# A change to a kernel

A Trainium2 kernel in Tile. Each change is traced through the code before it is run; then its result is given, and at the end why.

## The inputs

The reference program's inputs, by name, type and shape:

~~~text
x: float32 [8192, 32]
src: int32 [262144]
dst: int32 [262144]
edge_attr_32: float32 [262144, 32]
edge_attr_4: float32 [262144, 4]
edge_type_64: int32 [262144]
edge_weight: float32 [262144]
L0_gnn_weight: float32 [64, 32, 32]
L3_gnn_W1: float32 [32, 64]
L3_gnn_b1: float32 [64]
L3_gnn_W2: float32 [64, 256]
L3_gnn_b2: float32 [256]
L3_gnn_si_w0: float32 [8, 8]
L3_gnn_si_w1: float32 [8, 8]
~~~

## The kernel

This version passes the check below. Parts that the changes do not touch are left out, as marked.

~~~python
from contextlib import ExitStack
import numpy as np
import concourse.bacc as bacc
import concourse.bass as bass
import concourse.tile as tile
from concourse import mybir
from concourse._compat import with_exitstack
from concourse.bass_utils import run_bass_kernel_spmd
from concourse.masks import make_identity
FP = mybir.dt.float32
BF = mybir.dt.bfloat16
I32 = mybir.dt.int32
AF = mybir.ActivationFunctionType
OP = mybir.AluOpType
AX = mybir.AxisListType
PSUM = bass.MemoryType.PSUM
DRAM = bass.MemoryType.DRAM
P = 128
N = 8192
E = 262144
D = 32
R = 64
NB = N // P
# ... lines 24 to 27 left out
TT = E // P
GT = 8
GG = TT // GT
WS = N // GG
WT = 32
LC = 8
NC = E // P
TG = 4
# ... lines 36 to 38 left out
NG = NSLOT // GE
SG = 8
NSG = NG // SG
ST = SG * TG
NT = NSLOT // P
W = 40
BC = 16
CH = 64
CC = 512
NCC = P * D // CC
class Flow:
    def __init__(self, tc, engine, name):
        self.e, self.n, self.seen = engine, 0, {}
        self.sem = tc.alloc_semaphore(f"{name}_done")
    def after(self, *marks):
        for sem, n in filter(None, marks):
            if self.seen.get(id(sem), 0) < n:
                self.e.wait_ge(sem, n)
                self.seen[id(sem)] = n
        return self.e
    def mark(self, ins):
        ins.then_inc(self.sem, 1)
        self.n += 1
        self.seen_self = self.n
        return (self.sem, self.n)
class Landing:
    def __init__(self, tc, name):
        self.sem, self.n = tc.alloc_semaphore(name), 0
    def add(self, ins):
        ins.then_inc(self.sem, 16)
        self.n += 16
# ... lines 70 to 75 stand in the diff
    dram = ctx.enter_context(tc.tile_pool(name="fdram", bufs=1, space=DRAM))
    const = ctx.enter_context(tc.tile_pool(name="fconst", bufs=1))
# ... lines 78 to 123 stand in the diff
                v = v.rearrange("p (a b c) -> p a b c", b=shape[1], c=shape[2])
            elif len(shape) == 4:
                v = v.rearrange("p (a b c d) -> p a b c d", b=shape[1], c=shape[2], d=shape[3])
# ... lines 127 to 179 stand in the diff
                    c = (2 * k + h) * 512
# ... lines 181 to 234 stand in the diff
            lo, hi = 0, LC
            while 4 * (d0 + lo) + j < 0:
                lo += 1
            while 4 * (d0 + hi - 1) + j >= GG:
                hi -= 1
# ... lines 240 to 336 stand in the diff
    hs = cut(3, 512)
    si_s, sis = cut(P), cut(P)
    z = cut(NB, D)
    zx = cut(2, P)
    ef = cut(3, 2, 512)
    sh = cut(3, WT, 4)
    a0 = cut(2, WT, 16)
    vs = cut(WT, 8, 3)
    a1 = cut(WT, 8)
    vm = cut(2, WT, 3, 8)
    MW = 344
    NP, NO = 5, 5
    p = cut(NP, 4, MW)
    pr = cut(2, 4, 64)
    red = cut(2, 4, 8)
    oh = cut(NO, 4, P)
    r1 = cut(24)
    S.after(*free)
    V.after(*free)
    c_ld = Landing(tc, "ld_c")
    for q in range(4):
        c_ld.add(S.e.dma_start(w1_s[q * D:(q + 1) * D, :], w1))
    c_ld.add(S.e.dma_start(b1_s[0:64], b1))
    c_ld.add(S.e.dma_start(w2_s[0:65], w2))
    zm = V.mark(V.e.memset(si_s, 0.0))
    for k in range(3):
        hm = V.mark(V.e.memset(hs[64:65, k], 1.0))
    S.after(zm)
    for q in range(4):
        c_in = c_ld.add(S.e.dma_start(si_s[q * D:(q + 1) * D, q * D:(q + 1) * D], si))
    e_ld = [Landing(tc, f"ld_ef{k}") for k in range(3)]
# ... lines 368 to 374 stand in the diff
        S.after(ef_free[k], sh_free[k])
        e_in = e_ld[k].add(S.e.dma_start(ef[:, k], a["ea32"][:, 2 * s:2 * s + 2, :]))
        s_in = s_ld[k].add(S.e.dma_start(sh[:, k].rearrange("p t c -> p (t c)"),
# ... lines 378 to 384 stand in the diff
        u = s % 2
        V.after(b["s"])
        sm = V.mark(V.e.tensor_scalar(shv, shv, ALPHA, None, op0=OP.mult))
        V.after(landed, sm)
        xv = xg[:, k]
        v = xv[:, :, 8:].rearrange("p t (i m) -> p t i m", m=3)
        vmk = V.mark(V.e.tensor_tensor(vs, v, shv[:, :, None, 1:4].to_broadcast([P, WT, 8, 3]), op=OP.mult))
        V.e.tensor_tensor(a0[:, u, :, 0:8], xv[:, :, 0:8], shv[:, :, 0:1].to_broadcast([P, WT, 8]), op=OP.mult)
        V.e.tensor_tensor(vm[:, u].rearrange("p t m i -> p t i m"), v,
                          shv[:, :, None, 0:1].to_broadcast([P, WT, 8, 3]), op=OP.mult)
        V.after(vmk)
        rm = V.mark(V.e.tensor_reduce(a1, vs, AX.X, OP.add))
        V.after(rm)
        b["f"] = V.mark(V.e.tensor_scalar(a0[:, u, :, 8:16], a1, float(C110), None, op0=OP.mult))
    V.after(c_in)
    V.after(V.mark(V.e.tensor_scalar(sis, si_s, float(SI), None, op0=OP.mult)))
# ... lines 401 to 407 stand in the diff
    for j in range(NB // 4):
        xv = x_b[:, 4 * j:4 * j + 4, :].rearrange("p d f -> p (d f)")
        u = j % 2
        PE.after(zf[u])
        tm = PE.mark(PE.e.transpose(bank[:, 3 + u, 0:P], xv, ident))
        A.after(tm)
        am = A.mark(A.e.activation(zx[:, u], bank[:, 3 + u, 0:P], AF.Copy))
        PE.after(am, sv)
        pm = PE.mark(PE.e.matmul(bank[:, 5 + u, 0:P], zx[:, u], sis, start=True, stop=True))
        V.after(pm)
        zf[u] = zm = V.mark(V.e.tensor_add(z[:, 4 * j:4 * j + 4, :].rearrange("p d f -> p (d f)"),
                                           bank[:, 5 + u, 0:P], xv))
    PE.after(*zf)
    A.after(c_in, hm)
    h_free = zm
    w_free = [zm, zm]
    agg_free = [zm, zm]
    quad = {}
    w_mark = {}
    nxt = [0]
    done = 0
# ... lines 429 to 432 left out
    def hidden(q):
# ... lines 434 to 436 left out
        pm = PE.mark(PE.e.matmul(bank[0:64, 2, :], w1_s[r * D:(r + 1) * D, :],
# ... lines 438 to 445 left out
    for q in range(NQ + 4):
        if q + 1 < NQ:
            hidden(q + 1)
        if q < NQ:
            k, wp = w_bank()
            PE.after(quad[q]["h"], w_free[k])
            for t in range(4):
                ins = PE.e.matmul(wp[:, t, :], hs[0:65, q % 3, t * P:(t + 1) * P], w2_s[0:65], start=True, stop=True)
# ... lines 454 to 456 left out
        if 0 <= c < NQ:
            g = c // 2
            PE.after(quad[c + 2]["v"], agg_free[g % 2] if c % 2 == 0 else None)
            for t in range(4):
                ins = PE.e.matmul(bank[:, g % 2, 0:MW], oh[:, c % NO, t, :], p[:, c % NP, t, :],
                                  start=(c % 2 == 0 and t == 0), stop=(c % 2 == 1 and t == 3))
            quad[c]["a"] = PE.mark(ins)
        prev = (V.sem, V.n)
# ... lines 465 to 471 left out
        ins = None
        if 0 <= q - 2 < NQ:
            c = q - 2
            ins = V.e.tensor_tensor(p[:, c % NP, :, 320:344].rearrange("p t (o m) -> p t o m", m=3),
# ... lines 476 to 478 left out
        if 0 <= q - 1 < NQ:
            ins = V.e.tensor_reduce(red[:, (q - 1) % 2], pr[:, (q - 1) % 2].rearrange("p t (o i) -> p t o i", i=8),
                                    AX.X, OP.add)
        if q < NQ:
# ... lines 483 to 497 left out
            ins = one_hot(oh[:, q % NO], 4 * q, 4)
        if ins is not None:
# ... lines 500 to 504 left out
                if q % 8 == 7:
                    taken[batch[s]["xg"]] = d
            if 0 <= q - 2 < NQ and (q - 2) % 8 == 7:
                s = (q - 2) // 8
                sh_free[s % 3] = d
                if s + 3 < NS:
                    fetch(s + 3)
        c = q - 3
        if 0 <= c < NQ and c % 2 == 1:
            g = c // 2
            V.after(quad[c]["a"])
            V.e.tensor_reduce(win[:, g, 0:8], bank[:, g % 2, 0:128].rearrange("p (o k) -> p o k", k=16), AX.X, OP.add)
            rm = V.mark(V.e.tensor_reduce(r1, bank[:, g % 2, 128:320].rearrange("p (mo i) -> p mo i", i=8), AX.X, OP.add))
            V.after(rm)
            gm = V.mark(V.e.tensor_tensor(win[:, g, 8:].rearrange("p (o m) -> p o m", m=3),
                                          bank[:, g % 2, 320:344].rearrange("p (o m) -> p o m", m=3),
                                          r1.rearrange("p (m o) -> p o m", o=8), op=OP.add))
# ... lines 522 to 528 stand in the diff
    nc = tc.nc
    V, A, G, T = nc.vector, nc.scalar, nc.gpsimd, nc.tensor
    dram = ctx.enter_context(tc.tile_pool(name="dram", bufs=1, space=DRAM))
    const = ctx.enter_context(tc.tile_pool(name="const", bufs=1))
    recs = dram.tile([NSLOT, W], FP, name="recs")
    ytab = dram.tile([N * R, D], FP, name="ytab")
    xtabs = [dram.tile([N, D], FP, name=f"xtab{i}") for i in range(3)]
    parts = [dram.tile([NG, P, D], FP, name=f"parts{i}") for i in range(4)]
    ident = const.tile([P, P], FP, name="ident")
    make_identity(nc, ident)
    iota_n = const.tile([P, P], FP, name="iota_n")
    G.iota(iota_n, pattern=[[1, P]], base=0, channel_multiplier=0, allow_small_or_imprecise_dtypes=True)
    iota_p = const.tile([P, 1], FP, name="iota_p")
    G.iota(iota_p, pattern=[[0, 1]], base=0, channel_multiplier=1, allow_small_or_imprecise_dtypes=True)
    eps = const.tile([P, 1], FP, name="eps")
    V.memset(eps, EPS)
    ones_f = const.tile([P, P], FP, name="ones_f")
    V.memset(ones_f, 1.0)
    gsel = const.tile([P, 5, NB], FP, name="gsel")
    with ExitStack() as ph:
        big = ph.enter_context(tc.tile_pool(name="big", bufs=1))
        wk = ph.enter_context(tc.tile_pool(name="wk", bufs=2))
        rp = ph.enter_context(tc.tile_pool(name="rp", bufs=3))
        ps = ph.enter_context(tc.tile_pool(name="ps", bufs=1, space=PSUM))
# ... lines 553 to 561 left out
        V.tensor_scalar(bk_i, dst_i, 7, None, op0=OP.arith_shift_right)
        bk = big.tile([P, NC], BF, name="bk")
        V.tensor_copy(bk, bk_i)
        lo_i = big.tile([P, NC], I32, name="lo_i")
        V.tensor_scalar(lo_i, dst_i, 127, None, op0=OP.bitwise_and)
# ... lines 567 to 570 left out
        upper = big.tile([P, P], FP, name="upper")
        V.tensor_scalar(upper, iota_n, iota_p, None, op0=OP.is_gt)
# ... lines 573 to 585 left out
        T.matmul(nb_ps, cnt, ones_f, start=True, stop=True)
# ... lines 587 to 596 left out
        G.iota(gid, pattern=[[P, 5]], base=0, channel_multiplier=1, allow_small_or_imprecise_dtypes=True)
# ... lines 598 to 609 left out
        half = big.tile([P, NB, 2], FP, name="half")
        G.iota(half, pattern=[[2, NB], [0, 2]], base=0, channel_multiplier=0, allow_small_or_imprecise_dtypes=True)
        par_i = big.tile([P, 1], I32, name="par_i")
        G.iota(par_i, pattern=[[0, 1]], base=0, channel_multiplier=1)
        par_j = big.tile([P, 1], I32, name="par_j")
        V.tensor_scalar(par_j, par_i, 1, None, op0=OP.bitwise_and)
# ... lines 616 to 622 left out
        T.matmul(pre_ps, m2, pn, start=True, stop=True)
        pre = big.tile([P, 2], FP, name="pre")
# ... lines 625 to 635 left out
        V.tensor_scalar(s_(4), s_(3), float(GE), s_(2), op0=OP.mult, op1=OP.add)
# ... lines 637 to 640 left out
        G.iota(jv, pattern=[[1, half_ge]], base=0, channel_multiplier=0, allow_small_or_imprecise_dtypes=True)
        V.tensor_scalar(s_(7), par, float(half_ge), None, op0=OP.mult)
        jw = big.tile([P, half_ge], FP, name="jw")
        V.tensor_scalar(jw, jv, s_(7), None, op0=OP.add)
        used = big.tile([P, half_ge], FP, name="used")
        V.tensor_scalar(used, jw, s_(1), s_(6), op0=OP.is_lt, op1=OP.mult)
        ppos = big.tile([P, half_ge], I32, name="ppos")
        V.scalar_tensor_tensor(ppos, jw, s_(5), used, op0=OP.add, op1=OP.add)
# ... lines 649 to 657 left out
        G.iota(iota_b, pattern=[[1, NB], [0, BC]], base=0, channel_multiplier=0, allow_small_or_imprecise_dtypes=True)
        before = big.tile([P, BC, BC], BF, name="before")
        V.tensor_tensor(before, iota_n[:, :BC, None].to_broadcast([P, BC, BC]),
                        iota_n[:, None, :BC].to_broadcast([P, BC, BC]), op=OP.is_gt)
        w0_s = big.tile([D, R * D], FP, name="w0_s")
# ... lines 663 to 668 left out
            xT = wk.tile([D, P], FP, name="xT")
            A.activation(xT, tp, AF.Copy)
            yp = ps.tile([P, R * D], FP, name="py")
            for k in range(4):
                T.matmul(yp[:, k * 512:(k + 1) * 512], xT, w0_s[:, k * 512:(k + 1) * 512], start=True, stop=True)
            ys = wk.tile([P, R * D], FP, name="ys")
# ... lines 675 to 677 left out
        V.tensor_scalar(run, gstart, float(GE), None, op0=OP.mult)
# ... lines 679 to 686 left out
            rec = rp.tile([P, CH, W], FP, name="rec")
# ... lines 688 to 705 left out
                oh = wk.tile([P, NB, BC], BF, name="oh")
# ... lines 707 to 710 left out
                pp = ps.tile([P, 2, NB], FP, name="pp", bufs=2)
                T.matmul(pp[:, 0], upper_b, s, start=True, stop=True)
                T.matmul(pp[:, 1], ones_b, s, start=True, stop=True)
                base = wk.tile([P, NB], FP, name="base")
# ... lines 715 to 729 left out
    keep = ctx.enter_context(tc.tile_pool(name="keep", bufs=1))
# ... lines 731 to 736 left out
        G.indirect_dma_start(out=dest, out_offset=None, in_=table,
                             in_offset=bass.IndirectOffsetOnAxis(ap=idx, axis=0))
    def layer(l, table, x_in, x_out):
        with ExitStack() as ph:
            sb = ph.enter_context(tc.tile_pool(name=f"sb{l}", bufs=2))
            pst = ph.enter_context(tc.tile_pool(name=f"ps{l}", bufs=1, space=PSUM))
# ... lines 743 to 764 left out
                idx = sb.tile([P, ST], I32, name="idx", bufs=3)
                V.tensor_copy(idx, meta[:, ts, 1 if l == 0 else 0])
                xg = sb.tile([P, ST, D], FP, name="xg", bufs=3)
# ... lines 768 to 770 left out
                    msg = sb.tile([P, ST, D], FP, name="msg")
# ... lines 772 to 778 left out
                    oh = sb.tile([P, TG, P], FP, name="oh", bufs=4)
# ... lines 780 to 787 left out
        with ExitStack() as ph:
            sb = ph.enter_context(tc.tile_pool(name=f"ln{l}", bufs=2))
            pst = ph.enter_context(tc.tile_pool(name=f"lnps{l}", bufs=2, space=PSUM))
# ... lines 791 to 804 left out
                acc = pst.tile([NB, CC], FP, name="acc")
# ... lines 806 to 824 left out
                yc = sb.tile([NB, nn, D], FP, name="yc")
                V.tensor_sub(yc, y, st[:, 1, :, None].to_broadcast([NB, nn, D]))
                sq = sb.tile([NB, nn, D], FP, name="sq")
# ... lines 828 to 836 left out
    def edge_products(sb, pst, g, rc, xg, w1_s, b1_s, w2_s, hts):
# ... lines 838 to 847 left out
        vm = sb.tile([P, ST, 3, 8], FP, name="vm")
        V.tensor_tensor(vm.rearrange("p t m i -> p t (m i)").rearrange("p t (m i) -> p t i m", i=8), v,
                        sh[:, :, None, 0:1].to_broadcast([P, ST, 8, 3]), op=OP.mult)
        msg = sb.tile([P, ST, D], FP, name="msg")
# ... lines 852 to 892 left out
def gnn_kernel(ctx: ExitStack, tc, x, src, dst, ea32, ea4, et, ew, w0, w1, b1, w2, si, laid, out):
    nc = tc.nc
    keep = ctx.enter_context(tc.tile_pool(name="result", bufs=1))
    res, bad = in_order(tc, x, laid, w0, w1, b1, w2, si, keep)
    n_bad = nc.values_load(bad[0:1, 0:1], min_val=0, max_val=P)
    with tc.If(n_bad == 0) as fits:
        nc.sync.dma_start(out.rearrange("(d p) f -> p d f", p=P), res)
    with fits.Else():
        any_order(tc, x, src, dst, ea32, ea4, et, ew, w0, w1, b1, w2, si, out)
def kernel(**inputs):
    g = {k: np.asarray(v) for k, v in inputs.items()}
    w0 = g["L0_gnn_weight"].transpose(1, 0, 2).reshape(D, R * D)
    w2 = np.concatenate([g["L3_gnn_W2"], g["L3_gnn_b2"][None]]).reshape(65, 4, 8, 8)
    w2 = np.concatenate([
        w2[:, [0, 3]].transpose(0, 3, 1, 2).reshape(65, 128),
        w2[:, 1].transpose(0, 2, 1).reshape(65, 64),
        w2[:, 2].transpose(0, 2, 1).reshape(65, 64)], axis=1)
    si = np.zeros((D, D), g["L3_gnn_si_w0"].dtype)
    si[:8, :8] = g["L3_gnn_si_w0"]
    for m in range(3):
        si[8 + m::3, 8 + m::3] = g["L3_gnn_si_w1"]
    arrays = {
        "x": g["x"], "src": g["src"], "dst": g["dst"], "ea32": g["edge_attr_32"], "ea4": g["edge_attr_4"],
# ... lines 916 to 922 stand in the diff
    laid = {f"laid_{k}": np.ascontiguousarray(v) for k, v in laid.items()}
    nc = bacc.Bacc("TRN2", target_bir_lowering=False, num_devices=1)
    args = [nc.dram_tensor(k, v.shape, mybir.dt.from_np(v.dtype), kind="ExternalInput").ap()
            for k, v in arrays.items()]
    more = {k[5:]: nc.dram_tensor(k, v.shape, mybir.dt.from_np(v.dtype), kind="ExternalInput").ap()
            for k, v in laid.items()}
    out = nc.dram_tensor("out_x", (N, D), FP, kind="ExternalOutput").ap()
    with tile.TileContext(nc) as tc:
        gnn_kernel(tc, *args, more, out)
    r = run_bass_kernel_spmd(nc, [arrays | laid], core_ids=[0])
    return r.results[0]["out_x"]
~~~

## The check

Each version is built for the chip and then run in the instruction-level simulator with its race detector on. The run must end, and the outputs must be finite and agree with the reference within bounds. A version can fail by a data race, a semaphore race, a deadlock, NaN or inf, wrong values, a read of memory that it has not written, or a refusal by the build. The simulator fills memory that was never written with NaN and refuses most reads of bytes that still belong to an earlier tile. Tile gives a tile its slot at its first write; tiles of one tag take their slots in the order in which the code first writes them, while other ready work may be reordered; a deadlock over slots is found when the kernel is built.

## Change 1, to the kernel above

~~~diff
--- before.py
+++ after.py
@@ -70,6 +70,10 @@
         return (self.sem, self.n)
     def mark(self):
         return (self.sem, self.n)
+MS = 64
+NU = N // 8
+CB = 256
+AW = 41200
 @with_exitstack
 def in_order(ctx: ExitStack, tc, x, a, w0, w1, b1, w2, si, keep):
     nc = tc.nc
@@ -78,46 +82,50 @@
     pool = ctx.enter_context(tc.tile_pool(name="fps", bufs=1, space=PSUM))
     m = {}
     m["ytab"] = dram.tile([N * R, D], FP, name="fytab")
-    m["xtabs"] = [dram.tile([N, D], FP, name=f"fxtab{i}") for i in range(3)]
+    m["xtab"] = dram.tile([N, D], FP, name="fxtab")
+    m["hist"] = dram.tile([8, GG + 4, 16], FP, name="fhist")
+    m["amat"] = dram.tile([P, NU * 512], FP, name="famat")
+    m["cmat"] = dram.tile([P, NU * 512], BF, name="fcmat")
     def sb(name, shape, dt=FP):
         m[name] = const.tile(shape, dt, name="f_" + name)
-    for name in ("x_a", "x_b"):
-        sb(name, [P, NB, D])
-    for name, dt in (("src", I32), ("row", I32), ("rel", FP), ("ew", FP)):
+    sb("x_b", [P, NB, D])
+    for name, dt in (("src", I32), ("row", I32), ("rel", FP)):
         sb(name, [P, TT], dt)
     sb("ident", [P, P])
     sb("shift", [P, 10 * WS])
     sb("iota_s", [P, P])
-    sb("eps", [P, 1])
-    sb("ones", [P, 1])
-    sb("ok", [P, 4])
-    sb("win", [P, GG, D])
-    sb("xg", [P, 4, WT, D])
+    sb("stack", [P, D])
+    sb("small", [P, 8])
     sb("lnf", [P, 3, LC * D])
     sb("lns", [P, 4, LC])
-    sb("arena", [P, 24 * 1024 - 512])
+    sb("arena", [P, AW])
     m["bank"] = pool.tile([P, 8, 512], FP, name="bank")
-    res = keep.tile([P, NB, D], FP, name="res")
+    res = keep.tile([P, NB, D], FP, name="x_a")
+    m["x_a"] = res
     bad = keep.tile([1, 1], I32, name="bad")
     with tc.tile_critical():
-        raw_layers(tc, x, a, w0, w1, b1, w2, si, m, res, bad)
+        raw_layers(tc, x, a, w0, w1, b1, w2, si, m, bad)
     return res, bad
-def raw_layers(tc, x, a, w0, w1, b1, w2, si, m, res, bad):
+def raw_layers(tc, x, a, w0, w1, b1, w2, si, m, bad):
     nc = tc.nc
     PE, V, A, G, S = (Flow(tc, e, n) for e, n in ((nc.tensor, "pe"), (nc.vector, "dve"), (nc.scalar, "act"),
                                                   (nc.gpsimd, "pool"), (nc.sync, "sp")))
     bank, arena = m["bank"], m["arena"]
-    x_a, x_b, src, row, rel, ew = (m[k] for k in ("x_a", "x_b", "src", "row", "rel", "ew"))
-    ident, shift, eps, ok, win, xg = (m[k] for k in ("ident", "shift", "eps", "ok", "win", "xg"))
-    ytab, xtabs = m["ytab"], m["xtabs"]
+    x_a, x_b, src, row, rel = (m[k] for k in ("x_a", "x_b", "src", "row", "rel"))
+    ident, shift, stack, small = (m[k] for k in ("ident", "shift", "stack", "small"))
+    iota_s = m["iota_s"]
+    ytab, xtab, hist, amat, cmat = (m[k] for k in ("ytab", "xtab", "hist", "amat", "cmat"))
     class Carve:
-        def __init__(self):
-            self.at = 0
-        def __call__(self, *shape, parts=P):
+        def __init__(self, at=0):
+            self.at = at
+        def __call__(self, *shape, dt=FP, parts=P):
             n = int(np.prod(shape))
-            v = arena[:parts, self.at:self.at + n]
-            self.at += n
-            assert self.at <= arena.shape[1], self.at
+            words = n if dt != BF else n // 2
+            v = arena[:parts, self.at:self.at + words]
+            if dt != FP:
+                v = v.bitcast(dt)
+            self.at += words
+            assert self.at <= AW, self.at
             if len(shape) == 2:
                 v = v.rearrange("p (a b) -> p a b", b=shape[1])
             elif len(shape) == 3:
@@ -127,53 +135,105 @@
             return v
     def load(q, sem, dest, source):
         return Landing(tc, sem).add(q.e.dma_start(dest, source))
+    def now(f):
+        return (f.sem, f.n)
+    def own(f, ins):
+        mk = f.mark(ins)
+        f.after(mk)
+        return mk
+    cut = Carve()
+    meta_l = cut(P, 32, dt=BF)
+    meta_k = cut(P, 32, dt=BF)
+    meta_w = cut(P, 32)
+    oh_l = cut(2, 16, P)
+    oh_k = cut(2, 16, 2, 64)
+    st_a = cut(2, 4, 2, 256)
+    st_c = cut(2, 4, 2, 256, dt=BF)
+    xg = cut(4, WT, D)
+    oh = cut(2, 16, P)
+    win = cut(GG, D)
+    end0 = cut.at
+    cut = Carve(8192)
+    rg = cut(64, MS, 3)
+    rgi = rg.rearrange("p a b c -> p (a b c)").bitcast(I32).rearrange("p (a b c) -> p a b c", b=MS, c=3)
+    oh_hi = Carve(8192)(512, 8, dt=BF)
+    oh_lo = Carve(8192 + 2048)(512, 16, dt=BF)
+    c8 = Carve(8192 + 2048 + 4096)(GG, 16, parts=8)
+    dg = Carve(8192 + 2048 + 4096 + 4096)
+    dg4, pre, idx = dg(4, 64), dg(2, 64), dg(64, dt=I32)
+    cut = Carve(8192 + 12288)
+    ys = cut(6, R * D)
+    xT = cut(NB // 4, P)
+    w0_s = cut(R * D)
+    digits = x_b.rearrange("p d f -> p (d f)")
+    hi_b = digits[:, 0:TT // 2].bitcast(BF)
+    lo_b = digits[:, TT // 2:TT].bitcast(BF)
+    tmp = Carve(end0)
+    iota = bank[:, 7, 0:P]
+    w_ps = bank[:, 7, P:P + 384]
     x_in = load(S, "ld_x", x_a, x.rearrange("(d p) f -> p d f", p=P))
-    cut = Carve()
-    w0_s = cut(R * D)
-    xT = cut(NB // 4, P)
-    ys = cut(2, 4, R * D)
-    tmp = [m["xg"].rearrange("p k t f -> p (k t f)")[:, k * TT:(k + 1) * TT].bitcast(I32) for k in range(2)]
-    base = m["win"].rearrange("p g f -> p (g f)")[:, 0:TT].rearrange("p (g t) -> p g t", t=GT)
     w_ld = Landing(tc, "ld_w0")
     for q in range(4):
         w_in = w_ld.add(A.e.dma_start(w0_s[q * D:(q + 1) * D, :], w0))
-    et_in = load(S, "ld_et", tmp[0], a["et"])
+    dsti = rel.bitcast(I32)
+    dst_in = load(S, "ld_dst", dsti, a["dst"])
+    row_in = load(S, "ld_et", row, a["et"])
     src_in = load(A, "ld_src", src, a["src"])
-    dst_in = load(S, "ld_dst", tmp[1], a["dst"])
-    ew_in = load(A, "ld_ew", ew, a["ew"])
-    iota = bank[:, 7, 0:P]
-    ids = m["shift"][:, 96:96 + P]
+    nxt = Carve(8192)(TT, dt=I32)
+    nxt_in = load(A, "ld_nxt", nxt, a["nxt"])
+    ids = shift[:, 96:96 + P]
     z0 = V.mark(V.e.memset(shift, 0.0))
-    g0 = G.mark(G.e.iota(m["iota_s"], pattern=[[1, P]], base=0, channel_multiplier=0,
+    g0 = G.mark(G.e.iota(iota_s, pattern=[[1, P]], base=0, channel_multiplier=0,
                          allow_small_or_imprecise_dtypes=True))
-    G.mark(G.e.memset(ident, 0.0))
-    G.after((G.sem, G.n))
+    own(G, G.e.memset(ident, 0.0))
     g1 = G.mark(G.e.affine_select(out=ident, in_=ident, compare_op=OP.not_equal, fill=1.0, base=0,
                                   pattern=[[-1, P]], channel_multiplier=1))
-    g2 = G.mark(G.e.iota(base, pattern=[[WS, GG], [0, GT]], base=-WS, channel_multiplier=0,
-                         allow_small_or_imprecise_dtypes=True))
+    base = Carve(8192 + 2048)(GG, GT, dt=I32)
+    g2 = G.mark(G.e.iota(base, pattern=[[WS, GG], [0, GT]], base=-WS, channel_multiplier=0))
+    upper = Carve(8192 + 4096)(P)
+    own(G, G.e.memset(upper, 1.0))
+    g3 = G.mark(G.e.affine_select(out=upper, in_=upper, compare_op=OP.is_gt, fill=0.0, base=0,
+                                  pattern=[[1, P]], channel_multiplier=-1))
+    eps, ok = small[:, 0:1], small[:, 2:6]
     V.e.memset(eps, EPS)
-    V.e.memset(m["ones"], 1.0)
+    V.e.memset(small[:, 1:2], 1.0)
     V.after(g0)
-    V.e.tensor_copy(iota, m["iota_s"])
+    V.e.tensor_copy(iota, iota_s)
     V.after(g1, z0)
-    v_id = V.mark(V.e.tensor_copy(ids, ident))
+    V.e.tensor_copy(ids, ident)
+    for q in range(4):
+        V.e.tensor_copy(stack[q * D:(q + 1) * D, :], ident[q * D:(q + 1) * D, q * D:(q + 1) * D])
+    v_id = V.mark(V.e.memset(small[:, 6:8], 0.0))
     PE.after(x_in, g1)
     half = {}
     for j in range(NB // 4):
-        b = 6 + j % 2 if j % 2 == 0 else 5
+        b = 5 + j % 2
         PE.after(half.get(b))
         tm = PE.mark(PE.e.transpose(bank[:, b, 0:P], x_a[:, 4 * j:4 * j + 4, :].rearrange("p d f -> p (d f)"), ident))
         V.after(tm)
         half[b] = V.mark(V.e.tensor_copy(xT[:, j, :], bank[:, b, 0:P]))
-    xt_done = half[5]
-    y_ld = [[Landing(tc, f"st_y{k}{q}") for q in range(4)] for k in range(2)]
+    V.after(src_in, row_in)
+    r0 = own(V, V.e.scalar_tensor_tensor(row, src, float(R), row, op0=OP.mult, op1=OP.add))
+    V.after(dst_in, nxt_in, g2)
+    own(V, V.e.tensor_tensor(nxt, dsti, nxt, op=OP.is_gt))
+    V.e.tensor_reduce(ok[:, 2:3], nxt, AX.X, OP.max)
+    own(V, V.e.tensor_tensor(dsti, dsti, base.rearrange("p g t -> p (g t)"), op=OP.subtract))
+    own(V, V.e.tensor_scalar(nxt, dsti, 4, None, op0=OP.arith_shift_right))
+    own(V, V.e.tensor_scalar(base.rearrange("p g t -> p (g t)"), dsti, 15, None, op0=OP.bitwise_and))
+    V.e.tensor_copy(hi_b, nxt)
+    V.e.tensor_copy(lo_b, base.rearrange("p g t -> p (g t)"))
+    own(V, V.e.tensor_copy(rel, dsti))
+    V.e.tensor_reduce(ok[:, 0:1], rel, AX.X, OP.max)
+    own(V, V.e.tensor_reduce(ok[:, 1:2], rel, AX.X, OP.min))
+    y_ld = [Landing(tc, f"st_y{k}") for k in range(6)]
     PE.after(w_in, half[6], half[5])
     freed = [None] * 3
     n = 0
     for j in range(NB // 4):
-        for k in range(2):
-            for q in range(4):
+        for q in range(4):
+            u = (4 * j + q) % 6
+            ld = y_ld[u]
+            for k in range(2):
                 yp = bank[:, 2 * (n % 3):2 * (n % 3) + 2, :]
                 PE.after(freed[n % 3])
                 for h in range(2):
@@ -181,54 +241,62 @@
                     ins = PE.e.matmul(yp[:, h], xT[q * D:(q + 1) * D, j, :], w0_s[q * D:(q + 1) * D, c:c + 512],
                                       start=True, stop=True)
                 pm = PE.mark(ins)
-                o = ys[:, j % 2, q, k * 1024:(k + 1) * 1024]
-                yf = yp.rearrange("p h c -> p (h c)")
-                ld = y_ld[j % 2][q]
-                if q % 2:
-                    V.after(pm, ld.mark() if j > 1 else None)
-                    done = V.mark(V.e.tensor_copy(o, yf))
-                else:
-                    A.after(pm, ld.mark() if j > 1 else None)
-                    done = A.mark(A.e.activation(o, yf, AF.Copy))
+                Q = V if q % 2 else A
+                Q.after(pm, ld.mark() if ld.n else None)
+                o, yf = ys[:, u, k * 1024:(k + 1) * 1024], yp.rearrange("p h c -> p (h c)")
+                done = Q.mark(Q.e.tensor_copy(o, yf) if q % 2 else Q.e.activation(o, yf, AF.Copy))
                 freed[n % 3] = done
                 n += 1
-                if k == 1:
-                    d = 4 * j + q
-                    Q = S if q % 2 else A
-                    Q.after(done)
-                    ld.add(Q.e.dma_start(ytab[d * P * R:(d + 1) * P * R, :].rearrange("(p r) f -> p (r f)", p=P),
-                                         ys[:, j % 2, q, :]))
-    y_done = [ld.mark() for lds in y_ld for ld in lds]
-    V.after(src_in, et_in, dst_in, g2)
-    r0 = V.mark(V.e.scalar_tensor_tensor(row, src, float(R), tmp[0], op0=OP.mult, op1=OP.add))
-    V.after(V.mark(V.e.tensor_copy(rel, tmp[1])))
-    V.after(V.mark(V.e.tensor_sub(rel, rel, base.rearrange("p g t -> p (g t)"))))
-    V.e.tensor_reduce(ok[:, 0:1], rel, AX.X, OP.max)
-    V.after(V.mark(V.e.tensor_reduce(ok[:, 1:2], rel, AX.X, OP.min)))
-    V.after(V.mark(V.e.tensor_scalar(ok[:, 2:3], ok[:, 0:1], float(P - 1), None, op0=OP.is_gt)))
-    om = V.mark(V.e.tensor_scalar(ok[:, 3:4], ok[:, 1:2], 0.0, ok[:, 2:3], op0=OP.is_lt, op1=OP.max))
-    PE.after(om, *freed)
-    pm = PE.mark(PE.e.matmul(bank[0:1, 0, 0:1], ok[:, 3:4], m["ones"], start=True, stop=True))
-    V.after(pm)
-    setup = V.mark(V.e.tensor_copy(bad, bank[0:1, 0, 0:1]))
-    A.after(setup)
+            d = 4 * j + q
+            Q = S if q % 2 else A
+            Q.after(done)
+            ld.add(Q.e.dma_start(ytab[d * P * R:(d + 1) * P * R, :].rearrange("(p r) f -> p (r f)", p=P), ys[:, u, :]))
+    y_done = [ld.mark() for ld in y_ld]
     g_ld = [Landing(tc, f"gath{k}") for k in range(4)]
     state = {"n": 0}
     taken = [None] * 4
-    def gathers(table, idx, s):
+    def indirect(dest, table, ix):
+        return G.e.indirect_dma_start(out=dest, out_offset=None, in_=table,
+                                      in_offset=bass.IndirectOffsetOnAxis(ap=ix, axis=0))
+    def gathers(table, ix, s):
         k = state["n"] % 4
         state["n"] += 1
         G.after(taken[k])
         for t in range(WT):
-            G.e.indirect_dma_start(out=xg[:, k, t, :], out_offset=None, in_=table[:, :],
-                                   in_offset=bass.IndirectOffsetOnAxis(ap=idx[:, s * WT + t:s * WT + t + 1], axis=0)
-                                   ).then_inc(g_ld[k].sem, 16)
+            indirect(xg[:, k, t, :], table[:, :], ix[:, s * WT + t:s * WT + t + 1]).then_inc(g_ld[k].sem, 16)
         g_ld[k].n += 16 * WT
         return k, g_ld[k].mark()
     lnf, lns = m["lnf"], m["lns"]
-    x_st = [Landing(tc, f"st_x{l}") for l in range(3)]
+    x_st = Landing(tc, "st_x")
     ln_last = [None]
-    def normalize(l, c, acc, acc_free, wins, x_in, x_out):
+    def normalize(l, c, acc, pm, x_in, x_out, x3=None):
+        ds = slice(c * LC, (c + 1) * LC)
+        y, yc, sq = (lnf[:, k].rearrange("p (d f) -> p d f", f=D) for k in range(3))
+        V.after(pm, ln_last[0])
+        read = own(V, V.e.tensor_add(y, acc.rearrange("p (d f) -> p d f", f=D), x_in[:, ds, :]))
+        own(V, V.e.tensor_reduce(lns[:, 0], y, AX.X, OP.add))
+        own(V, V.e.tensor_scalar(lns[:, 1], lns[:, 0], 1.0 / D, None, op0=OP.mult))
+        vm = V.mark(V.e.tensor_sub(yc, y, lns[:, 1, :, None].to_broadcast([P, LC, D])))
+        A.after(vm)
+        V.after(A.mark(A.e.activation(sq, yc, AF.Square)))
+        A.after(V.mark(V.e.tensor_reduce(lns[:, 2], sq, AX.X, OP.add)))
+        V.after(A.mark(A.e.activation(lns[:, 0], lns[:, 2], AF.Sqrt, bias=eps, scale=1.0 / D)))
+        own(V, V.e.reciprocal(lns[:, 3], lns[:, 0]))
+        xo = x_out[:, ds, :]
+        ln_last[0] = V.mark(V.e.tensor_tensor(xo, yc, lns[:, 3, :, None].to_broadcast([P, LC, D]), op=OP.mult))
+        if x3 is not None:
+            r1, r2 = y, sq
+            V.after(ln_last[0])
+            own(V, V.e.tensor_copy(x3[:, ds, 0:D], xo))
+            own(V, V.e.tensor_sub(r1, xo, x3[:, ds, 0:D]))
+            own(V, V.e.tensor_copy(x3[:, ds, D:2 * D], r1))
+            own(V, V.e.tensor_sub(r2, r1, x3[:, ds, D:2 * D]))
+            ln_last[0] = V.mark(V.e.tensor_copy(x3[:, ds, 2 * D:], r2))
+        if l == 2:
+            S.after(ln_last[0])
+            x_st.add(S.e.dma_start(xtab.rearrange("(d p) f -> p d f", p=P)[:, ds, :], xo))
+        return read
+    def windows(c, acc, free):
         d0 = c * LC
         todo = []
         for j in [0, 1, 2, 3, -2, -1, 4]:
@@ -240,97 +308,288 @@
             if lo < hi:
                 todo.append((j, lo, hi))
         wv = win.rearrange("p (d j) f -> p d j f", j=4)
-        PE.after(acc_free, wins)
+        PE.after(*free)
         for n, (j, lo, hi) in enumerate(todo):
             g0 = 4 * (d0 + lo) + j
             ins = PE.e.matmul(acc[:, lo * D:hi * D].rearrange("p (d f) -> p d f", f=D),
                               shift[:, P - WS * j:2 * P - WS * j], wv[:, g0 // 4:g0 // 4 + hi - lo, g0 % 4, :],
                               start=(n == 0), stop=(n == len(todo) - 1))
-        pm = PE.mark(ins)
-        ds = slice(d0, d0 + LC)
-        y, yc, sq = (lnf[:, k].rearrange("p (d f) -> p d f", f=D) for k in range(3))
-        V.after(pm, ln_last[0])
-        read = V.mark(V.e.tensor_add(y, acc.rearrange("p (d f) -> p d f", f=D), x_in[:, ds, :]))
-        V.after(read)
-        V.after(V.mark(V.e.tensor_reduce(lns[:, 0], y, AX.X, OP.add)))
-        V.after(V.mark(V.e.tensor_scalar(lns[:, 1], lns[:, 0], 1.0 / D, None, op0=OP.mult)))
-        vm = V.mark(V.e.tensor_sub(yc, y, lns[:, 1, :, None].to_broadcast([P, LC, D])))
-        A.after(vm)
-        am = A.mark(A.e.activation(sq, yc, AF.Square))
-        V.after(am)
-        vm = V.mark(V.e.tensor_reduce(lns[:, 2], sq, AX.X, OP.add))
-        A.after(vm)
-        am = A.mark(A.e.activation(lns[:, 0], lns[:, 2], AF.Sqrt, bias=eps, scale=1.0 / D))
-        V.after(am)
-        V.after(V.mark(V.e.reciprocal(lns[:, 3], lns[:, 0])))
-        ln_last[0] = V.mark(V.e.tensor_tensor(x_out[:, ds, :], yc, lns[:, 3, :, None].to_broadcast([P, LC, D]),
-                                              op=OP.mult))
-        if l < 3:
-            S.after(ln_last[0])
-            x_st[l].add(S.e.dma_start(xtabs[l].rearrange("(d p) f -> p d f", p=P)[:, ds, :], x_out[:, ds, :]))
-        return read
+        return PE.mark(ins)
     def ready(c):
         return min(GG, 4 * (LC * (c + 1) - 1) + 5)
-    NS = TT // WT
-    cut = Carve()
-    oh = cut(2, WT, P)
-    msg = cut(2, WT, D)
-    oh_free = [None, None]
-    agg_free = [setup, setup]
-    acc_free = [setup, setup]
-    last_acc = 0
     def one_hot(o, t, n):
         return V.e.tensor_tensor(o, iota[:, None, :].to_broadcast([P, n, P]),
                                  rel[:, t:t + n, None].to_broadcast([P, n, P]), op=OP.is_equal)
-    for l, (table, x_in, x_out) in enumerate(((ytab, x_a, x_b), (xtabs[0], x_b, x_a), (xtabs[1], x_a, x_b))):
-        if l == 0:
-            G.after(setup, *y_done)
-            V.after(*y_done)
-        else:
-            G.after(x_st[l - 1].mark())
-        if l == 1:
-            V.after(ew_in)
-        done = 0
-        per = 512 // D
-        for s in range(NS):
-            k, landed = gathers(table, row if l == 0 else src, s)
-            o = s % 2
-            V.after(oh_free[o])
-            for t in range(0, WT, 16):
-                om = one_hot(oh[:, o, t:t + 16], s * WT + t, 16)
-            om = V.mark(om)
-            mv = xg[:, k]
-            if l == 1:
-                V.after(landed)
-                mv = msg[:, o]
-                taken[k] = om = V.mark(V.e.tensor_tensor(
-                    mv, xg[:, k], ew[:, s * WT:(s + 1) * WT, None].to_broadcast([P, WT, D]), op=OP.mult))
-            else:
-                PE.after(landed)
-            PE.after(om)
-            for t in range(WT):
-                g = (s * WT + t) // GT
+    v_set = now(V)
+    def count():
+        z = tmp(64, parts=8)
+        zm = V.mark(V.e.memset(z, 0.0))
+        S.after(zm)
+        h_ld = Landing(tc, "st_hist")
+        for g in (0, GG + 2):
+            h_ld.add(S.e.dma_start(hist[:, g:g + 2, :], z[:, 0:32].rearrange("p (g c) -> p g c", c=16)))
+        free, oh_done = None, None
+        for c in range(4):
+            ts = slice(512 * c, 512 * (c + 1))
+            V.after(oh_done)
+            V.e.tensor_tensor(oh_hi, iota[:, None, 0:8].to_broadcast([P, 512, 8]),
+                              hi_b[:, ts, None].to_broadcast([P, 512, 8]), op=OP.is_equal)
+            vm = V.mark(V.e.tensor_tensor(oh_lo, iota[:, None, 0:16].to_broadcast([P, 512, 16]),
+                                          lo_b[:, ts, None].to_broadcast([P, 512, 16]), op=OP.is_equal))
+            PE.after(vm, free, *freed)
+            for t in range(512):
+                g = t // GT
+                ins = PE.e.matmul(bank[0:8, 3 + g // 32, (g % 32) * 16:(g % 32) * 16 + 16], oh_hi[:, t, :], oh_lo[:, t, :],
+                                  start=(t % GT == 0), stop=(t % GT == GT - 1))
+            oh_done = PE.mark(ins)
+            A.after(oh_done)
+            free = A.mark(A.e.activation(c8[:, 64 * c:64 * (c + 1), :].rearrange("p (b g) c -> p b (g c)", b=2),
+                                         bank[0:8, 3:5, :], AF.Copy))
+        S.after(free)
+        hm = h_ld.add(S.e.dma_start(hist[:, 2:GG + 2, :], c8))
+        return hm
+    def begins(hm):
+        S.after(hm)
+        d_ld = Landing(tc, "ld_deg")
+        for i in range(4):
+            for h in range(2):
+                v = hist[2 * (3 - i) + h, i:i + GG, :].rearrange("(p b) c -> p b c", b=2)
+                dm = d_ld.add(S.e.dma_start(dg4[:, i, :].rearrange("p (b h c) -> p b h c", h=2, c=16)[:, :, h, :], v))
+        V.after(dm)
+        own(V, V.e.tensor_add(dg4[:, 0:2, :], dg4[:, 0:2, :], dg4[:, 2:4, :]))
+        own(V, V.e.tensor_add(dg4[:, 2, :], dg4[:, 0, :], dg4[:, 1, :]))
+        deg = dg4[:, 2, :]
+        V.e.tensor_reduce(ok[:, 3:4], deg, AX.X, OP.max)
+        own(V, V.e.tensor_copy(pre[:, 0, :], deg))
+        k = 1
+        f = 0
+        while k < 64:
+            V.e.tensor_copy(pre[:, 1 - f, 0:k], pre[:, f, 0:k])
+            own(V, V.e.tensor_add(pre[:, 1 - f, k:], pre[:, f, k:], pre[:, f, 0:64 - k]))
+            k *= 2
+            f = 1 - f
+        vm = own(V, V.e.tensor_sub(pre[:, 1 - f, :], pre[:, f, :], deg))
+        PE.after(vm, g3)
+        pm = PE.mark(PE.e.matmul(bank[:, 3, 0:1], upper, pre[:, f, 63:64], start=True, stop=True))
+        V.after(pm)
+        own(V, V.e.tensor_copy(small[:, 7:8], bank[:, 3, 0:1]))
+        im = V.mark(V.e.tensor_scalar(idx, pre[:, 1 - f, :], small[:, 7:8], None, op0=OP.add))
+        own(V, V.e.tensor_scalar(ok[:, 0:1], ok[:, 0:1], float(P - 1), None, op0=OP.is_gt))
+        own(V, V.e.tensor_scalar(ok[:, 1:2], ok[:, 1:2], 0.0, ok[:, 0:1], op0=OP.is_lt, op1=OP.max))
+        own(V, V.e.tensor_scalar(ok[:, 2:3], ok[:, 2:3], 0.0, ok[:, 1:2], op0=OP.is_gt, op1=OP.max))
+        om = V.mark(V.e.tensor_scalar(ok[:, 3:4], ok[:, 3:4], float(MS), ok[:, 2:3], op0=OP.is_gt, op1=OP.max))
+        PE.after(om)
+        pm = PE.mark(PE.e.matmul(bank[0:1, 4, 0:1], ok[:, 3:4], small[:, 1:2], start=True, stop=True))
+        V.after(pm)
+        own(V, V.e.tensor_copy(bad, bank[0:1, 4, 0:1]))
+        return im
+    def records(im):
+        node = tmp(64)
+        nm = G.mark(G.e.iota(node, pattern=[[1, 64]], base=0, channel_multiplier=64,
+                             allow_small_or_imprecise_dtypes=True))
+        G.after(im)
+        r_ld = Landing(tc, "ld_rec")
+        for k in range(64):
+            rm = r_ld.add(indirect(rg[:, k].rearrange("p s f -> p (s f)"), a["rec"], idx[:, k:k + 1]))
+        return nm, node, rm
+    def slots(nm, node, rm):
+        V.after(nm, rm)
+        keyi, key = rgi[:, :, :, 1], rg[:, :, :, 1]
+        srci, srcf = rgi[:, :, :, 0], rg[:, :, :, 0]
+        hold = Carve(8192 + 12288 + 512)(64, MS)
+        holdi = hold.rearrange("p a b -> p (a b)").bitcast(I32).rearrange("p (a b) -> p a b", b=MS)
+        V.after(*y_done)
+        own(V, V.e.tensor_copy(key, keyi))
+        V.e.tensor_scalar(holdi, srci, 7, None, op0=OP.arith_shift_right)
+        own(V, V.e.tensor_tensor(key, key, node[:, :, None].to_broadcast([P, 64, MS]), op=OP.subtract))
+        own(V, V.e.tensor_scalar(key, key, 0.0, 1000.0, op0=OP.not_equal, op1=OP.mult))
+        own(V, V.e.tensor_scalar(srci, srci, 127, None, op0=OP.bitwise_and))
+        V.e.tensor_copy(srcf, srci)
+        own(V, V.e.tensor_copy(hold, holdi))
+        vm = V.mark(V.e.tensor_tensor(key, key, hold, op=OP.add))
+        PE.after(vm)
+        free = [None] * 4
+        n = 0
+        for f, dest in ((0, meta_l), (1, meta_k), (2, meta_w)):
+            for k4 in range(8):
+                b = n % 4
+                n += 1
+                PE.after(free[b])
+                for k in range(4):
+                    kp = 4 * k4 + k
+                    ins = PE.e.transpose(bank[:, 3 + b, k * P:(k + 1) * P],
+                                         rg[:, 2 * kp:2 * kp + 2, :, f].rearrange("p h s -> p (h s)"), ident)
+                pm = PE.mark(ins)
+                A.after(pm)
+                free[b] = A.mark(A.e.activation(dest[:, :, 4 * k4:4 * k4 + 4].rearrange("p n k -> p k n"),
+                                                bank[:, 3 + b, :].rearrange("p (k n) -> p k n", n=P), AF.Copy))
+        return now(A)
+    oh_used = [None, None]
+    bank_free = [None, None]
+    st_ld = [Landing(tc, f"st_m{k}") for k in range(2)]
+    w_up = [None]
+    units = [0]
+    def matrices(i):
+        b, pp, k0 = i % 2, i // 2, 16 * (i % 2)
+        WB = 24
+        if i % WB == 0:
+            n = min(WB * 16, CB * 16 - i * 16)
+            own(V, V.e.tensor_copy(w_ps[:, 0:n], meta_w.rearrange("p n k -> p (n k)")[:, i * 16:i * 16 + n]))
+        V.after(oh_used[b])
+        own(V, V.e.tensor_tensor(oh_k[:, b, :, 0, :], iota[:, None, 0:64].to_broadcast([P, 16, 64]),
+                                 meta_k[:, pp, k0:k0 + 16, None].to_broadcast([P, 16, 64]), op=OP.is_equal))
+        V.e.tensor_tensor(oh_l[:, b], iota[:, None, :].to_broadcast([P, 16, P]),
+                          meta_l[:, pp, k0:k0 + 16, None].to_broadcast([P, 16, P]), op=OP.is_equal)
+        wo = (i % WB) * 16
+        vm = V.mark(V.e.tensor_tensor(oh_k[:, b, :, 1, :], oh_k[:, b, :, 0, :],
+                                      w_ps[:, wo:wo + 16, None].to_broadcast([P, 16, 64]), op=OP.mult))
+        PE.after(vm)
+        for q in range(4):
+            bk = 3 + 2 * (units[0] % 2)
+            PE.after(bank_free[units[0] % 2])
+            for j in range(4):
+                for h in range(2):
+                    hs_ = slice(64 * h, 64 * h + 64)
+                    ins = PE.e.matmul(bank[:, bk + h, :].rearrange("p (c s j) -> p c s j", s=64, j=4)[:, :, :, j],
+                                      oh_l[hs_, b, 4 * q + j, :], oh_k[hs_, b, 4 * q + j], start=True, stop=True)
+            pm = PE.mark(ins)
+            A.after(pm, st_ld[b].mark() if q == 0 and st_ld[b].n else None)
+            A.e.activation(st_c[:, b, q], bank[:, bk:bk + 2, 0:256], AF.Copy)
+            bank_free[units[0] % 2] = am = A.mark(A.e.activation(st_a[:, b, q], bank[:, bk:bk + 2, 256:512], AF.Copy))
+            units[0] += 1
+        oh_used[b] = pm
+        S.after(am)
+        st_ld[b].add(S.e.dma_start(amat[:, 2048 * i:2048 * (i + 1)], st_a[:, b].rearrange("p u h c -> p (u h c)")))
+        st_ld[b].add(S.e.dma_start(cmat[:, 2048 * i:2048 * (i + 1)], st_c[:, b].rearrange("p u h c -> p (u h c)")))
+    NS = TT // WT
+    oh_free = [None, None]
+    agg_free = [freed[0], freed[0]]
+    acc_free = [None]
+    G.after(r0, *y_done)
+    V.after(*y_done)
+    PE.after(*freed)
+    FIRST = 8
+    made = 0
+    done = 0
+    per = 512 // D
+    for s in range(NS):
+        if s == 0:
+            hm = count()
+        if s == 1:
+            im = begins(hm)
+        if s == 4:
+            nm, node, rm = records(im)
+        if s == 5:
+            am = slots(nm, node, rm)
+            V.after(am)
+        k, landed = gathers(ytab, row, s)
+        g0 = s * WT // GT
+        for h in range(2):
+            V.after(oh_free[h])
+            om = V.mark(one_hot(oh[:, h], s * WT + 16 * h, 16))
+            PE.after(landed, om)
+            for t in range(16):
+                g = (s * WT + 16 * h + t) // GT
                 bk = (g // per) % 2
                 if t % GT == 0 and g % per == 0:
                     PE.after(agg_free[bk])
                 c = g % per
-                ins = PE.e.matmul(bank[:, bk, c * D:(c + 1) * D], oh[:, o, t, :], mv[:, t, :],
+                ins = PE.e.matmul(bank[:, bk, c * D:(c + 1) * D], oh[:, h, t, :], xg[:, k, 16 * h + t, :],
                                   start=(t % GT == 0), stop=(t % GT == GT - 1))
-            oh_free[o] = pm = PE.mark(ins)
-            if l != 1:
-                taken[k] = pm
-            g += 1
-            if g % per == 0:
-                A.after(pm)
-                agg_free[bk] = am = A.mark(A.e.activation(win[:, g - per:g, :].rearrange("p g f -> p (g f)"),
-                                                          bank[:, bk, :], AF.Copy))
-                while done < NB // LC and ready(done) <= g:
-                    ac = 2 + last_acc % 2
-                    last_acc += 1
-                    acc_free[ac - 2] = normalize(l, done, bank[:, ac, 0:LC * D], acc_free[ac - 2], am, x_in, x_out)
-                    done += 1
+            oh_free[h] = pm = PE.mark(ins)
+        taken[k] = pm
+        g += 1
+        if g % per == 0:
+            A.after(pm)
+            agg_free[bk] = am = A.mark(A.e.activation(win[:, g - per:g, :].rearrange("p g f -> p (g f)"),
+                                                      bank[:, bk, :], AF.Copy))
+            while done < NB // LC and ready(done) <= g:
+                pm = windows(done, bank[:, 2, 0:LC * D], (acc_free[0], am))
+                acc_free[0] = normalize(0, done, bank[:, 2, 0:LC * D], pm, x_a, x_b)
+                done += 1
+        if s >= FIRST:
+            upto = min(CB, (s - FIRST + 1) * CB // (NS - FIRST - 1))
+            while made < upto:
+                matrices(made)
+                made += 1
+    stored = [ld.mark() for ld in st_ld]
     cut = Carve()
-    free = [oh_free[0], oh_free[1], ln_last[0]]
+    buf = [cut(16384), cut(16384)]
+    x3 = cut(NB, 3 * D, dt=BF)
+    sums = cut(2, 512)
+    end = (now(PE), now(V), now(A), *stored)
+    S.after(*end)
+    V.after(now(PE), now(A))
+    A.after(now(PE), now(V))
+    buf_free = [None, None]
+    m_ld = [Landing(tc, f"ld_m{k}") for k in range(2)]
+    seq = [(1, c) for c in range(32)] + [(2, c) for c in range(16)]
+    land = {}
+    def bring(n):
+        if n < len(seq):
+            l, c = seq[n]
+            b = n % 2
+            S.after(buf_free[b])
+            if l == 1:
+                land[n] = m_ld[b].add(S.e.dma_start(buf[b], amat[:, c * 16384:(c + 1) * 16384]))
+            else:
+                land[n] = m_ld[b].add(S.e.dma_start(buf[b].bitcast(BF), cmat[:, c * 32768:(c + 1) * 32768]))
+    bring(0)
+    bring(1)
+    PE.after(ln_last[0])
+    sum_bank = [None, None]
+    sum_free = [None, None]
+    out_free = [None, None]
+    pend = None
+    outs = [0]
+    def turn(l, c, n, am):
+        nb = 2 if l == 1 else 4
+        kk = 128 if l == 1 else 96
+        o = outs[0] % 2
+        d0 = c * nb % LC
+        PE.after(am, out_free[o] if d0 == 0 else None)
+        for d in range(nb):
+            ins = PE.e.matmul(bank[:, 2 + o, (d0 + d) * D:(d0 + d + 1) * D], sums[0:kk, n % 2, d * P:(d + 1) * P],
+                              stack[0:kk, :], start=True, stop=True)
+        sum_free[n % 2] = pm = PE.mark(ins)
+        if d0 + nb == LC:
+            out_free[o] = normalize(l, c * nb // LC, bank[:, 2 + o, 0:LC * D], pm, x_b if l == 1 else x_a,
+                                    x_a if l == 1 else x_b, x3 if l == 1 else None)
+            outs[0] += 1
+    for n, (l, c) in enumerate(seq):
+        b = n % 2
+        nn = 256 if l == 1 else 512
+        if n == 32:
+            turn(*pend)
+            pend = None
+            PE.after(ln_last[0])
+        PE.after(land[n], sum_bank[b])
+        mv = (buf[b] if l == 1 else buf[b].bitcast(BF)).rearrange("p (u h s j) -> p s u h j", h=2, s=64, j=4)
+        for s in range(64):
+            if l == 1:
+                q = s % 4
+                ins = PE.e.matmul(bank[q * D:(q + 1) * D, b, 0:256].rearrange("p (u h j) -> p u h j", h=2, j=4),
+                                  x_b[:, s, :], mv[:, s], start=(s < 4), stop=(s >= 60), tile_position=(0, q * D))
+            else:
+                ins = PE.e.matmul(bank[0:96, b, 0:512].rearrange("p (u h j) -> p u h j", h=2, j=4),
+                                  x3[:, s, :], mv[:, s], start=(s == 0), stop=(s == 63))
+        buf_free[b] = pm = PE.mark(ins)
+        bring(n + 2)
+        kk = 128 if l == 1 else 96
+        A.after(pm, sum_free[b])
+        sum_bank[b] = am = A.mark(A.e.activation(
+            sums[0:kk, b, 0:nn].rearrange("p (u j h) -> p u h j", h=2, j=4),
+            bank[0:kk, b, 0:nn].rearrange("p (u h j) -> p u h j", h=2, j=4), AF.Copy))
+        if pend:
+            turn(*pend)
+        pend = (l, c, n, am)
+    turn(*pend)
+    cut = Carve()
+    xg = cut(4, WT, D)
+    win = cut(GG, D)
+    free = [now(PE), now(V), now(A)]
+    taken[:] = [None] * 4
+    G.after(*free)
     w1_s = cut(64)
     b1_s = cut(1)
     w2_s = cut(256)
@@ -368,7 +627,7 @@
     s_ld = [Landing(tc, f"ld_sh{k}") for k in range(3)]
     ef_free, sh_free = [None] * 3, [None] * 3
     NQ = TT // 4
-    G.after(x_st[2].mark())
+    G.after(x_st.mark())
     batch = {}
     def fetch(s):
         k = s % 3
@@ -378,7 +637,7 @@
                                          a["ea4"][:, 4 * s * WT:4 * (s + 1) * WT]))
         batch[s] = dict(e=e_in, s=s_in)
     def factors(s):
-        k, landed = gathers(xtabs[2], src, s)
+        k, landed = gathers(xtab, src, s)
         b = batch[s]
         b["xg"] = k
         shv = sh[:, s % 3]
@@ -401,7 +660,7 @@
     fetch(0)
     fetch(1)
     fetch(2)
-    PE.after(*free, *agg_free)
+    PE.after(*free)
     A.after(*free)
     sv = (V.sem, V.n)
     zf = [None, None]
@@ -522,7 +781,8 @@
             agg_free[g % 2] = gm
             while done < NB // LC and ready(done) <= g + 1:
                 k, wp = w_bank()
-                w_free[k] = normalize(3, done, bank[:, 3 + 2 * k, 0:LC * D], w_free[k], gm, z, res)
+                acc = bank[:, 3 + 2 * k, 0:LC * D]
+                w_free[k] = normalize(3, done, acc, windows(done, acc, (w_free[k], gm)), z, x_a)
                 done += 1
 @with_exitstack
 def any_order(ctx: ExitStack, tc, x, src, dst, ea32, ea4, et, ew, w0, w1, b1, w2, si, out):
@@ -916,7 +1176,10 @@
         "et": g["edge_type_64"], "ew": g["edge_weight"], "w0": w0, "w1": g["L3_gnn_W1"],
         "b1": g["L3_gnn_b1"].reshape(64, 1), "w2": w2, "si": si,
     }
-    laid = {k: arrays[k].reshape(TT, P).T for k in ("src", "dst", "et", "ew")}
+    laid = {k: arrays[k].reshape(TT, P).T for k in ("src", "dst", "et")}
+    laid["nxt"] = np.append(arrays["dst"][1:], arrays["dst"][-1:]).reshape(TT, P).T
+    rec = np.stack([arrays["src"], arrays["dst"], arrays["ew"].view(np.int32)], axis=1)
+    laid["rec"] = np.concatenate([rec, np.full((MS, 3), -1, np.int32)]).view(np.float32)
     laid["ea4"] = arrays["ea4"].reshape(TT, P, 4).transpose(1, 0, 2).reshape(P, TT * 4)
     laid["ea32"] = arrays["ea32"].reshape(P, 4, 512, D).transpose(1, 3, 0, 2).reshape(P, P, 512)
     arrays = {f"in_{k}": np.ascontiguousarray(v) for k, v in arrays.items()}
~~~

### Trace

1. The diff, hunk by hunk.
- Constants `MS`, `NU`, `CB`, `AW = 41200`.
- `in_order`: DRAM `xtab`, `hist`, `amat`, `cmat`; SBUF `stack`, `small`, larger `arena`; `res` becomes `x_a`; `Carve` gains an offset and a dtype.
- Setup: new arena carves, `hi_b`/`lo_b` inside `x_b`, `iota` and `w_ps` in bank 7, `dst` loaded into `rel`, `nxt`, `base`, `upper`; integer DVE block.
- `ytab` loop: six `ys` slots, banks 0 to 5.
- `normalize` is split from `windows`; one `x_st`.
- `count`, `begins`, `records`, `slots`, `matrices`: banks 3 to 7, run inside the layer 0 loop.
- Layers 1 and 2 as dense matmuls through `buf`, `x3`, `sums`, banks 0 to 3.
- Layer 3: renames; `PE.after(*free)`; host arrays `nxt`, `rec`.

2. Arena offsets in words. `meta_l` 0, `meta_k` 2048, `meta_w` 4096, `oh_l` 8192, `oh_k` 12288, `st_a` 16384, `st_c` 20480, `xg` 22528, `oh` 26624, `win` 30720, `end0` 38912. Aliases: `rg` 8192–20480; `oh_hi` and `nxt` 8192–10240; `base` 10240–12288; `upper` 12288–12416; `oh_lo` 10240–14336; `c8` 14336–18432; `dg` from 18432; `ys` 20480–32768; `xT` 32768; `w0_s` 34816–36864. The second phase needs 32768 + 3072 + 1024 = 36864, under `AW`.

3. SBUF space. Arena 164800 bytes, `x_b` 8192, `src`/`row`/`rel` 24576, `ident` 512, `shift` 10·32·4 = 1280, `iota_s` 512, `stack` 128, `small` 32, `lnf` 3072, `lns` 128, `x_a` 8192, `bad` about 32. Total 211456, against about 208 KiB = 212992. It fits by about 1.5 KiB. DRAM `amat` is 128·524288·4 = 256 MiB; the Trainium skill does not say what a DRAM tile may hold.

4. The transpose loop. `b = 5 + j % 2`, each reuse waits on `half.get(b)`, and `PE.after(w_in, half[6], half[5])` precedes the `ytab` matmuls. Closed.

5. The DVE block. `V.e.tensor_reduce(ok[:, 2:3], nxt, ...)` reads `nxt` unmarked. The next marked line, `own(V, ...tensor_tensor(dsti, dsti, base...))`, waits on a later DVE instruction before `nxt` is overwritten. The read-after-write pairs (`nxt` to `hi_b`, `base` to `lo_b`, `rel` to the reduces) each have an `own` wait between. `tensor_copy(rel, dsti)` is in place at equal element size. These stand.

6. The `ytab` loop. For d = 0..5, `ld.n` is 0 and nothing is waited; d = 6 uses u = 0 and waits `st_y0` ≥ 16, the store of d = 0. Both halves k are copied by the same `Q`, and the store waits on the second mark. Banks cycle by n % 3 behind `freed`. With n = 0..127, `freed[1]` is n = 127 (DVE), `freed[0]` is n = 126 (DVE), `freed[2]` is n = 125 (ACT). `PE.after(*freed)` covers all three, and `G.after(r0, *y_done)` covers the `xg`-over-`ys` reuse.

7. Does `upper` survive until its reader? It is written by `own(G, G.e.memset(upper, 1.0))` and `g3 = G.mark(G.e.affine_select(out=upper, ...))` at words 12288–12416. Its only reader is in `begins` at s = 1: `PE.e.matmul(bank[:, 3, 0:1], upper, pre[:, f, 63:64], ...)`. Before that, at s = 0, `count` writes `oh_lo = Carve(8192 + 2048)(512, 16, dt=BF)`: 8192 bf16 = 4096 words, 10240–14336. `upper` begins 2048 words in, which is bf16 element 4096, t = 256, and spans 256 bf16, t = 256..271. All four trips c write the whole of `oh_lo`. At s = 1 those words hold one-hot bf16 pairs of c = 3, not a triangle. Read as fp32 they are 0, 1.0 or a subnormal 0x00003F80.

8. Is that overwrite ordered after the GpSimd write? The Pool marks are g0 = 1, the `ident` memset 2, g1 = 3, g2 = 4, the `upper` memset 5, g3 = 6. DVE waits on `g0`, `g1` and `V.after(dst_in, nxt_in, g2)`, so on 4 at most. Indirect chains before `count`: DVE waits on PE transposes and `ytab` matmuls, where PE has waited only on `g1`; on `y_done`, whose stores follow ACT and DVE copies with no Pool wait; on input loads. The one wait on `g3` is `PE.after(vm, g3)` in `begins`, issued after `count`. So Pool writes 5 and 6 to words 12288–12416 and the first DVE `tensor_tensor(oh_lo, ...)` at c = 0 touch the same bytes with no chain between them. That is a write-write race, present on every schedule as an ordering gap.

9. The rest of `count`. `oh_hi` over `nxt` and `oh_lo` over `base` follow the `own` waits of step 5. The bank is `3 + g // 32` for g = 0..63; each group's `start` clears bits only, and earlier groups in the bank are complete. `free` guards banks 3:5 between trips, and `c8` matches [8, 2, 512]. `hist` rows 0:2 and 258:260 are zeroed, 2:258 are stored, and `hm` = 48 covers all three.

10. `begins`, should the race of step 8 go unreported. The prefix across partitions uses the clobbered `upper`. On average a column sums about 8 of 128 partition totals of roughly 2048, so `idx` stays finite and probably in range but wrong. `records` then gathers the wrong rows, `key` is mostly nonzero, and `amat`/`cmat` come out nearly empty, so layers 1 and 2 are wrong. `bad` depends only on `ok`, so the fallback `any_order` is not taken. Bank 4 in the last matmul is ordered through `dm`, `hm` and `free`.

11. `records`. `G.after(im)` orders the gather into `rg` 8192–20480 after `begins`' index write. `rg` covers `dg4`, `pre` and `idx` at 18432–18880, which is 10240 words in, so k = 53..55 (192 words each). Those gathers overwrite `idx` while other gathers in flight read it, and later ones take indices from record data. This is a second race, at s = 4.

12. `slots`. `hold` at 20992–25088 overlaps `xg` slots 0 to 2 (22528–25600). Gathers of s = 4 land in slot 0 and are read by PE under `taken[0]`; DVE waits only on `nm`, `rm` and `y_done` before writing `holdi`. The s = 5 gather into slot 1 waits only on `taken[1]`. A third race, at s = 5.

13. Layers 1 and 2, briefly. `buf_free`, `sum_bank`, `sum_free` and `out_free` guard each reuse, and the four column tiles use separate quadrants, each with `start` at s < 4. No earlier fault arises there.

14. Weighing. The space fits narrowly, and a build refusal (mixed integer and float operands, the 256 MiB DRAM tile) remains possible but is not shown by the printed lines. In the run, the first fault is step 8, the unordered Pool and DVE writes over `upper` at s = 0. The races of steps 11 and 12 follow, and the wrong values of step 10 would appear only at the end. The forecast is a data race.

Verdict before the run: it fails with a data race (chance of passing: 2 in 100).

### Result

The version failed with a data race.

~~~text
RaceCondition: Single-core race (core 0)
WRITE(f_arena_82) without proper synchronization with prior op WRITE(f_arena_82) which is Pool instruction #11, but this WRITE is only synchronized with Pool instructions through #9.
Prior Instruction I-107 :  PL TensorScalarAffineSelect wait:S[pool_done]>=5 out=[dt.float32@f_arena_82_set+12288:[[41200, 128], [1, 128]]] in=[R[Pool_zero], dt.float32@f_arena_82_set+12288:[[41200, 128], [1, 128]]] base=0 pattern=[[1, 128]] channel_multiplier=-1 compare_op=AluOpType.is_gt fill_value=nan  update:S[pool_done]++1
Current Instruction I-1053 : DVE TensorTensor out=[dt.bfloat16@f_arena_82_set+20480:[[82400, 128], [1, 8192]]] in=[dt.float32@bank_83_set+3584:[[4096, 128], [0, 512], [1, 16]], dt.bfloat16@f_x_b_71_set+2048:[[4096, 128], [1, 512], [0, 16]]] op=AluOpType.is_equal  update:S[dve_done]++1
~~~

## Why change 1 failed

Another version passed the same check. Against the failing version (the hunks that bear on the fault; 6 others are left out):

~~~diff
--- before.py
+++ after.py
@@ -95,6 +96,7 @@
     sb("shift", [P, 10 * WS])
     sb("iota_s", [P, P])
     sb("stack", [P, D])
+    sb("upper", [P, P])
     sb("small", [P, 8])
     sb("lnf", [P, 3, LC * D])
     sb("lns", [P, 4, LC])
@@ -159,8 +161,8 @@
     oh_hi = Carve(8192)(512, 8, dt=BF)
     oh_lo = Carve(8192 + 2048)(512, 16, dt=BF)
     c8 = Carve(8192 + 2048 + 4096)(GG, 16, parts=8)
-    dg = Carve(8192 + 2048 + 4096 + 4096)
-    dg4, pre, idx = dg(4, 64), dg(2, 64), dg(64, dt=I32)
+    dg = Carve(8192 + 12288)
+    dg4, pre, idx, idx2 = dg(4, 64), dg(2, 64), dg(64, dt=I32), dg(64, dt=I32)
     cut = Carve(8192 + 12288)
     ys = cut(6, R * D)
     xT = cut(NB // 4, P)
@@ -190,7 +192,7 @@
                                   pattern=[[-1, P]], channel_multiplier=1))
     base = Carve(8192 + 2048)(GG, GT, dt=I32)
     g2 = G.mark(G.e.iota(base, pattern=[[WS, GG], [0, GT]], base=-WS, channel_multiplier=0))
-    upper = Carve(8192 + 4096)(P)
+    upper = m["upper"]
     own(G, G.e.memset(upper, 1.0))
     g3 = G.mark(G.e.affine_select(out=upper, in_=upper, compare_op=OP.is_gt, fill=0.0, base=0,
                                   pattern=[[1, P]], channel_multiplier=-1))
@@ -396,9 +401,8 @@
         V.after(nm, rm)
         keyi, key = rgi[:, :, :, 1], rg[:, :, :, 1]
         srci, srcf = rgi[:, :, :, 0], rg[:, :, :, 0]
-        hold = Carve(8192 + 12288 + 512)(64, MS)
+        hold = Carve(4096)(64, MS)
         holdi = hold.rearrange("p a b -> p (a b)").bitcast(I32).rearrange("p (a b) -> p a b", b=MS)
-        V.after(*y_done)
         own(V, V.e.tensor_copy(key, keyi))
         V.e.tensor_scalar(holdi, srci, 7, None, op0=OP.arith_shift_right)
         own(V, V.e.tensor_tensor(key, key, node[:, :, None].to_broadcast([P, 64, MS]), op=OP.subtract))
~~~

`upper = Carve(8192 + 4096)(P)` places the triangle at arena words 12288–12416. `oh_lo = Carve(8192 + 2048)(512, 16, dt=BF)` spans 8192 bf16 = 4096 words, 10240–14336, and contains it. The message names the pair: I-107 is `g3 = G.mark(G.e.affine_select(out=upper, ...))` at +12288, and I-1053 is `tensor_tensor(oh_lo, ...)` in `count`, at bf16 +20480 = word 10240.

The rule comes from the code: in `tile_critical` these engines are ordered by the `after` waits. The highest Pool mark that DVE awaits before `count` is `V.after(dst_in, nxt_in, g2)`, value 4, likely the message's #9; `g3` is 6. The only wait on it, `PE.after(vm, g3)` in `begins`, comes after `count`.

The repair, `sb("upper", [P, P])` with `upper = m["upper"]`, gives the triangle its own tile. That is a cure. A DVE wait on `g3` would only silence the check, since `oh_lo` would still overwrite `upper` before the matmul in `begins` reads it. A chip would be harmed too: the prefix behind `idx` would be built from one-hot data (not run).

The passing version also lacks the two later overlaps: `dg` moves to 20480, past `rg` (8192–20480), and `hold` to 4096–8192, clear of `xg`.

The trace in hindsight. Step 8 decided it, on the offsets of steps 2 and 7; `wait:S[pool_done]>=5` in the message confirms its count of Pool marks. One detail is false: step 11 says of k = 53..55 "Those gathers overwrite `idx`". `idx` lies at 18816–18880, 10624–10688 words into `rg`, inside gather k = 55 alone (10560–10752); 53 and 54 hit `dg4` and `pre`. The overlap stands. The run settles the doubts of steps 3 and 14: the build accepted the SBUF total, the 256 MiB `amat` and the mixed operands. Step 10's "probably in range" was an estimate; steps 10 to 12 are not run.

To carry over. When a change carves aliased buffers from one arena at hand-written offsets under manual semaphores, work out each word range, halving counts for bf16. For each overlap check that the earlier buffer's last reader precedes the later buffer's first writer, with a wait between the engines.
